# A change to a kernel

A Trainium2 kernel in raw Bass. Each change is traced through the code before it is run; then its result is given, and at the end why.

## The inputs

From the reference program:

~~~python
kernel_name = 'mk_decoder_postln_d1_seqx_r4_3ec612'
~~~

The reference program's inputs, by name, type and shape:

~~~text
x: float32 [8, 256, 256]
ctx_1024: float32 [8, 256, 256]
L0_attn_w_qkv: float32 [256, 768]
L0_attn_b_qkv: float32 [768]
L0_attn_w_proj: float32 [256, 256]
L0_attn_b_proj: float32 [256]
L0_xattn_Wq: float32 [256, 256]
L0_xattn_Wk: float32 [256, 256]
L0_xattn_Wv: float32 [256, 256]
L0_xattn_gru_wih: float32 [768, 256]
L0_xattn_gru_whh: float32 [768, 256]
L0_xattn_gru_bih: float32 [768]
L0_xattn_gru_bhh: float32 [768]
L0_xattn_slot_norm_w: float32 [256]
L0_xattn_input_norm_w: float32 [256]
L0_ffn_expert_sel: float32 [16, 256]
L0_ffn_keys: float32 [16, 256, 64]
L0_ffn_values: float32 [16, 64, 256]
L0_ffn_route_scale: float32 [1]
~~~

## The kernel

This version passes the check below. Parts that the changes do not touch are left out, as marked.

~~~python
from contextlib import ExitStack
import concourse.bass as bass
from concourse import mybir
F32, F32R, BF16 = mybir.dt.float32, mybir.dt.float32r, mybir.dt.bfloat16
ALU = mybir.AluOpType
ACT = mybir.ActivationFunctionType
AX = mybir.AxisListType
B, T, D = 8, 256, 256
P = 128
H, DH = 16, 16
NT = T // P
NC = D // P
# ... lines 13 to 16 left out
PAIRS = B // 2
LN_EPS, RMS_EPS = 1e-5, 1e-6
MASKED = -1e30
HI, LO = 0, 1
PASSES = ((HI, HI), (HI, LO), (LO, HI))
UNITS = 2 * ITERS
SQ = 384
ATTN_LINKS = 2 * 3
CROSS_LINKS = UNITS * 4 + 2 * 2
# ... lines 26 to 29 left out
def due(per, i, k, back=0, step=1):
    return (i * per + (1 - back) * per + k) * step
def decoder_layer(nc, x, ctx_in, w_qkv, b_qkv, w_proj, b_proj, wq, wk, wv, wih, whh, bih, bhh,
                  slot_w, input_w, expert_sel, keys, values, route_scale, out):
    stack = ExitStack()
    with stack:
        def sb(name, shape, dt=F32, where=stack):
            return where.enter_context(nc.sbuf_tensor(name, shape, dt))
# ... lines 38 to 40 left out
        passed = sem("passed")
        def event(name, per, step=1):
            events.append((sem(name), per * step))
            return events[-1][0]
# ... lines 45 to 49 left out
        half_neg = sb("half_neg", [P, 2])
        wqkv_hl = sb("wqkv_hl", [P, 2, NC, G3], F32R)
        wproj_hl = sb("wproj_hl", [P, 2, NC, D], F32R)
        qk_w_hl = sb("qk_w_hl", [P, 2, NC, D], F32R)
        v_w_hl = sb("v_w_hl", [P, 2, NC, G3], F32R)
# ... lines 55 to 64 left out
        slot_col = sb("slot_col", [P, NC])
# ... lines 66 to 68 left out
        x1T = sb("x1T", [P, NC, B * T])
# ... lines 70 to 108 left out
        s2 = ExitStack()
        c_in = sb("c_in", [P, 2, NT, D], where=s2)
        junk = sb("junk", [P, 2, NT, D], where=s2)
# ... lines 112 to 117 stand in the diff
        slots = sb("slots", [P, 2, NC, T], where=s2)
        slots_hl = sb("slots_hl", [P, 2, 2, NC, T], F32R, where=s2)
        sq = sb("sq", [P, NC, T], where=s2)
        s_ms = sb("s_ms", [P, 2, NT], where=s2)
        s_rs = sb("s_rs", [P, 2, NT], where=s2)
        rs_bc = sb("rs_bc", [P, 2, T], where=s2)
        attn = sb("attn", [P, 2, NT, T], where=s2)
        attn_hl = sb("attn_hl", [P, 2, 2, NT, T], F32R, where=s2)
        s_max = sb("s_max", [P, 2, NT], where=s2)
        s_sum = sb("s_sum", [P, 2, NT], where=s2)
        s_inv = sb("s_inv", [P, 2, NT], where=s2)
        tot = sb("tot", [P, T], where=s2)
        inv_tot = sb("inv_tot", [P, T], where=s2)
# ... lines 131 to 134 left out
        stats2 = sb("stats2", [P, NT, 6], where=s2)
        mv2 = sb("mv2", [P, NT, 2], where=s2)
        std2 = sb("std2", [P, 2, NT], where=s2)
# ... lines 138 to 159 left out
        def halves(b):
            return bank[b][:, :].rearrange("p (a n) -> p a n", a=2)
# ... lines 162 to 182 left out
        yn_ok, y_hi, y_lo = event("yn_ok", 2), event("y_hi", 2), event("y_lo", 2)
        pr_mm, u1_ok = event("pr_mm", 2), event("u1_ok", 2)
# ... lines 185 to 191 stand in the diff
        sl_ok, sl_hi, sl_lo = event("sl_ok", 8), event("sl_hi", 6), event("sl_lo", 6)
        sq_ok, sqs_ok = event("sq_ok", UNITS), event("sqs_ok", UNITS)
# ... lines 194 to 201 left out
        uu_ok, uT_mm = event("uu_ok", 2), event("uT_mm", 2)
        var2, rstd2, x2_ok = event("var2", 2), event("rstd2", 2), event("x2_ok", 2)
# ... lines 204 to 212 left out
        attn_chain, cross_chain, expert_chain = sem("attn_chain"), sem("cross_chain"), sem("expert_chain")
# ... lines 214 to 221 left out
        for j in range(2):
            for hp in range(H // 2 + 2):
# ... lines 224 to 230 left out
                        jobs1.append((("pT", n), 6 + e, (pT_even, pT_odd)[e], 16, n // 2 + 1))
                if hp == 2:
# ... lines 233 to 242 stand in the diff
            return [(("r", u), 4, r_ok, UNITS, u + 1), (("z", u), 5, zt_ok, UNITS, u + 1), (("hn", u), 6, g_ok, UNITS, u + 1),
# ... lines 244 to 253 stand in the diff
        EXPERT_ORDER += [("tT", 0), ("tT", 1), ("o", 0), ("o", 1)]
        jobs3 = []
        for name, n in EXPERT_ORDER:
            b, signal, per = {"tT": (n, tT_lo, 2), "lg": (2, lg_ok, 2), "lT": (0, lx_ok, 2), "gT": (1 - n, gT_lo, 2),
                              "h": (4 + n % 2, h_relu, 8), "gb": (6 + n % 2, h_ok, 8), "o": (2 + n, u3_ok, 2)}[name]
            jobs3.append(((name, n), b, signal, per, n + 1 + (per if name == "tT" else 0)))
        def bank_free(jobs, i, key):
            at = [job[0] for job in jobs].index(key)
            b = jobs[at][1]
            before = [job for job in jobs[:at] if job[1] == b]
            last = [job for job in jobs if job[1] == b][-1]
            _, _, signal, per, k = before[-1] if before else last
            return b, signal, due(per, i, k, back=0 if before else 1)
        def split3(pe, dst, left, right, first, last):
            for n, (a, b) in enumerate(PASSES):
                mm = pe.matmul(dst, left(a), right(b), start=first and n == 0, stop=last and n == 2,
                               skip_group_check=True)
            return mm
        def transpose4(pe, b, src):
            for c in range(2):
# ... lines 274 to 279 stand in the diff
        @block.sync
        def _(sp):
            for signal, count in events:
                sp.sem_inc(signal, count)
# ... lines 284 to 309 left out
            with sp.Fori(0, PAIRS) as i:
# ... lines 311 to 314 left out
                for j in range(2):
# ... lines 316 to 319 left out
                    for strip in range(4):
                        if j:
                            sp.wait_ge(s_mm, due(32, i, 4 * (strip + 1)))
                            sp.sem_inc(passed, 1)
                        else:
                            sp.wait_ge(s_mm, due(32, i, 16 + 4 * (strip + 1), back=1))
                            sp.sem_inc(passed, 1)
                        rows_in = slice(32 * strip, 32 * strip + 32)
                        for quad, part in enumerate((HI, LO, HI)):
                            sp.dma_start(f32(k_op[32 * quad:32 * quad + 32, :, :]).rearrange("p (c s) t -> p c s t", s=4)[:, :, strip, :],
                                         f32(k_hl[rows_in, j, part, :, :])).then_inc(ops_in[strip], 16)
                        for quad, part in enumerate((HI, HI, LO)):
# ... lines 332 to 334 left out
            sp.wait_ge(done[1], 4)
            with sp.Fori(0, PAIRS) as i:
# ... lines 337 to 342 stand in the diff
                for j in range(2):
                    sp.wait_ge(y_ok, due(2, i, j + 1))
                    sp.sem_inc(passed, 1)
                    sp.dma_start(out[i * 2 + j, :, :].rearrange("(t p) d -> p t d", p=P), y_out[:, j, :, :]).then_inc(stored[j], 16)
            for j in range(2):
                sp.wait_ge(stored[j], 16 * (PAIRS + 1))
        @block.gpsimd
        def _(pool):
# ... lines 351 to 371 left out
            with pool.Fori(0, PAIRS) as i:
# ... lines 373 to 380 left out
                for j in range(2):
                    pool.wait_ge(v_ok, due(2, i, j + 1))
                    if j:
                        pool.wait_ge(pv_mm, due(32, i, 16))
                        pool.sem_inc(passed, 1)
                    else:
                        pool.wait_ge(pv_mm, due(32, i, 32, back=1))
                        pool.sem_inc(passed, 1)
                    for t in range(NT):
                        for c in range(NC):
                            dst = v_pad[:, t, 8 * c:8 * c + 8, :].rearrange("p h n -> p (h n)")
                            diag = bass.AP(tensor=dst.tensor, offset=dst.offset,
                                           ap=[list(dst.ap[0]), [P + DH, 8], [1, DH]])
                            r = pool.tensor_tensor(diag, v_sb[:, j, t, c * P:(c + 1) * P].rearrange("p (h d) -> p h d", d=DH),
                                                   bv_row[:, c * P:(c + 1) * P].rearrange("p (h d) -> p h d", d=DH), ALU.add)
                    r.then_inc(vp_ok, 1)
                    pool.wait_ge(y_hi, due(2, i, j + 1))
                    pool.tensor_tensor(y_hl[:, LO, :, :], yn[:, :, :], f32(y_hl[:, HI, :, :]), ALU.subtract).then_inc(y_lo, 1)
# ... lines 399 to 413 stand in the diff
                    pool.tensor_tensor(s_rs[:, j, :], s_ms[:, j, :], half_neg[:, :], ALU.pow).then_inc(rs_ok, 1)
                def attn_lo(u):
                    j = u % 2
                    pool.wait_ge(at_hi, due(UNITS, i, u + 1))
                    pool.tensor_tensor(attn_hl[:, j, LO, :, :], attn[:, j, :, :],
                                                    f32(attn_hl[:, j, HI, :, :]), ALU.subtract).then_inc(at_lo, 1)
                norm(0)
                for u in range(UNITS):
# ... lines 422 to 424 left out
                    if u < UNITS - 2:
                        j = u % 2
# ... lines 427 to 434 stand in the diff
            pool.memset(f32(gateT_hl[:, :, :]), 0.0).then_inc(consts, 1)
            pool.memset(prb[:, :, NE:], -1.0).then_inc(consts, 1)
# ... lines 437 to 443 left out
            with pool.Fori(0, PAIRS) as i:
                for j in range(2):
                    for g in range(4):
                        n = 4 * j + g
                        pool.wait_ge(h_hi, due(8, i, n + 1))
                        pool.tensor_tensor(hid_hl[:, j, LO, 2 * g:2 * g + 2, :], hid[:, g, :, :],
                                                       f32(hid_hl[:, j, HI, 2 * g:2 * g + 2, :]), ALU.subtract).then_inc(h_lo, 1)
# ... lines 451 to 453 left out
        def _(act):
            def copy(dst, src, **kw):
                return act.activation(dst, src, ACT.Copy, **kw)
# ... lines 457 to 465 left out
            with act.Fori(0, PAIRS) as i:
# ... lines 467 to 487 left out
                for j in range(2):
# ... lines 489 to 496 left out
                    for hp in range(H // 2 + 1):
                        if hp < H // 2:
                            for qt in range(NT):
                                n = 16 * j + 2 * hp + qt
                                lo, size = (0, P) if qt == 0 else (P, 2 * P)
                                act.wait_ge(max_ok, due(32, i, n + 1))
                                at = 16 * j + 2 * hp - 2
                                if at >= 2:
                                    act.wait_ge(pT_mm, due(32, i, at))
                                else:
                                    act.wait_ge(pT_mm, due(32, i, 32 + at, back=1))
                                for e in range(2):
                                    r = act.activation(prob[:, hp % 2, e, lo:lo + size], halves(4 + qt)[:, e, 0:size],
                                                       ACT.Exp, bias=neg_max[:, hp, qt, e:e + 1],
                                                       accum_out=row_sum[:, qt, head(2 * hp + e):head(2 * hp + e) + 1])
# ... lines 512 to 515 left out
                    copy(inv_bc[:, :, :], halves(1)).then_inc(ib_ok, 1)
                    act.wait_ge(yn_ok, due(2, i, j + 1))
                    copy(y_hl[:, HI, :, :], yn[:, :, :]).then_inc(y_hi, 1)
                    act.wait_ge(x1T_mm, due(2, i, j + 1))
# ... lines 520 to 548 stand in the diff
                    if u:
                        act.wait_ge(sqs_ok, due(UNITS, i, u))
                    else:
                        act.wait_ge(sqs_ok, due(UNITS, i, UNITS, back=1))
                    act.activation(sq[:, :, :], slots[:, j, :, :], ACT.Square).then_inc(sq_ok, 1)
                def scale(u):
                    act.wait_ge(rb_mm, due(UNITS, i, u + 1))
                    copy(rs_bc[:, u % 2, :], bank[1][:, 0:T]).then_inc(rb_ok, 1)
                def soft(u):
                    j = u % 2
                    act.wait_ge(smax_ok, due(UNITS, i, u + 1))
                    for t in range(NT):
                        r = act.activation(attn[:, j, t, :], attn[:, j, t, :], ACT.Exp, bias=s_max[:, j, t:t + 1],
                                           accum_out=s_sum[:, j, t:t + 1])
# ... lines 563 to 581 left out
                def slots_hi(u):
                    j = u % 2
                    if u < UNITS - 2:
                        act.wait_ge(sl_ok, due(8, i, 2 + u + 1))
                        copy(slots_hl[:, j, HI, :, :], slots[:, j, :, :]).then_inc(sl_hi, 1)
                start(0)
                scale(0)
# ... lines 589 to 591 left out
                for u in range(UNITS):
                    if u + 1 < UNITS:
                        scale(u + 1)
                    reset_gate(u)
                    if u + 1 < UNITS:
                        soft(u + 1)
                    gates(u)
# ... lines 599 to 606 stand in the diff
                act.wait_ge(tT_mm, due(2, i, j + 1, back=1))
                copy(x2f[:, j, :, :], x2[:, bass.ds(i * (2 * NT) + j * NT, NT), :]).then_inc(xf_ok, 1)
            def text_hi(i, j):
                act.wait_ge(tT_mm, due(2, i, j + 1))
                act.wait_ge(h_mm, due(8, i, 4 * j + 4, back=1))
                copy(x2T_hl[:, j, HI, :, :], halves(j)).then_inc(tT_hi, 1)
            def experts(i, last):
                def exp_logits(j):
# ... lines 615 to 617 left out
                    else:
                        act.wait_ge(gt_ok, due(2, i, 2, back=1))
                    act.activation(prb[:, :, 0:NE], bank[0][:, 0:NT * NE].rearrange("p (t e) -> p t e", t=NT),
                                   ACT.Exp, scale=-1.0).then_inc(lx_ok, 1)
# ... lines 622 to 668 left out
        def _(dve):
            def sub_hi(dst, src, hi):
                return dve.tensor_tensor(dst, src, f32(hi), ALU.subtract)
            prep = [0]
            def step(ins):
# ... lines 674 to 733 left out
            def layer_norm(i, chain, per, src, stats, mv, std, var, rstd, k, result, ok):
                for t in range(NT):
                    ins = dve.bn_stats(stats[:, t, :], src(t))
                ins.then_inc(chain, 1)
                dve.wait_ge(chain, i * per + next_link())
                dve.sem_inc(passed, 1)
                for t in range(NT):
                    ins = dve.bn_aggr(mv[:, t, :], stats[:, t, :])
                ins.then_inc(chain, 1)
                dve.wait_ge(chain, i * per + next_link())
                dve.tensor_scalar(std[:, 0, :], mv[:, :, 1], LN_EPS, None, ALU.add).then_inc(var, 1)
                dve.wait_ge(rstd, due(2, i, k))
                for t in range(NT):
                    ins = dve.tensor_scalar(result(t), src(t), mv[:, t, 0:1], std[:, 1, t:t + 1], ALU.subtract, ALU.mult)
                ins.then_inc(ok, 1)
            with dve.Fori(0, PAIRS) as i:
# ... lines 750 to 776 left out
                for j in range(2):
# ... lines 778 to 785 left out
                    for hp in range(H // 2 + 1):
                        if hp < H // 2:
                            for qt in range(NT):
                                n = 16 * j + 2 * hp + qt
                                dve.wait_ge(s_mm, due(32, i, n + 1))
                                size = P if qt == 0 else 2 * P
# ... lines 792 to 804 left out
                    dve.tensor_tensor(yn[:, :, :], halves(3), inv_bc[:, :, :], ALU.mult).then_inc(yn_ok, 1)
                    dve.wait_ge(pr_mm, due(2, i, j + 1))
                    dve.wait_ge(xr_ok, due(2, i, j + 1))
                    dve.tensor_tensor(u1[:, :, :], halves(2), xr[:, j, :, :], ALU.add).then_inc(u1_ok, 1)
                    dve.wait_ge(u1_ok, due(2, i, j + 1))
                    layer_norm(i, attn_chain, ATTN_LINKS, lambda t: u1[:, t, :], stats1, mv1, std1, var1, rstd1, j + 1,
                               lambda t: u1[:, t, :], x1_ok)
# ... lines 812 to 839 stand in the diff
                def mean_square(u):
                    j = u % 2
                    dve.wait_ge(ss_mm, due(UNITS, i, u + 1))
                    dve.tensor_scalar(s_ms[:, j, :], bank[0][:, 0:NT], RMS_EPS, None, ALU.add).then_inc(ms_ok, 1)
                def soft(u):
# ... lines 845 to 852 stand in the diff
                def soft_sum(u):
                    j = u % 2
                    dve.wait_ge(e_ok, due(UNITS, i, u + 1))
                    dve.reciprocal(s_inv[:, j, :], s_sum[:, j, :]).then_inc(z_ok, 1)
                def totals(u):
                    dve.wait_ge(tt_mm, due(UNITS, i, u + 1))
                    dve.tensor_scalar(tot[:, :], bank[2][:, 0:T], RMS_EPS, None, ALU.add).then_inc(tt_ok, 1)
                    dve.wait_ge(tt_ok, due(UNITS, i, u + 1))
                    dve.reciprocal(inv_tot[:, :], tot[:, :]).then_inc(cross_chain, 1)
                def weights(u):
                    j = u % 2
                    dve.wait_ge(cross_chain, i * CROSS_LINKS + next_link())
# ... lines 865 to 868 left out
                def reset_gate(u):
                    dve.wait_ge(r_ok, due(UNITS, i, u + 1))
                    dve.tensor_scalar(gate_r[:, :, :], gate_r[:, :, :], 0.5, 0.5, ALU.mult, ALU.add).then_inc(cross_chain, 1)
                    dve.wait_ge(cross_chain, i * CROSS_LINKS + next_link())
                    dve.wait_ge(hn_mm, due(UNITS, i, u + 1))
                    for c in range(NC):
                        r = dve.scalar_tensor_tensor(gate_r[:, c, :], halves(6)[:, c, :], bhh_col[:, 2 * NC + c:2 * NC + c + 1],
                                                     gate_r[:, c, :], ALU.add, ALU.mult)
                    r.then_inc(g_ok, 1)
                def gates(u):
# ... lines 879 to 881 left out
                    dve.tensor_tensor(gate_r[:, :, :], halves(7), gate_r[:, :, :], ALU.add).then_inc(np_ok, 1)
                    dve.wait_ge(n_ok, due(UNITS, i, u + 1))
                    dve.tensor_tensor(diff[:, :, :], slots[:, j, :, :], cand[:, :, :], ALU.subtract).then_inc(cross_chain, 1)
                    dve.wait_ge(cross_chain, i * CROSS_LINKS + next_link())
                    dve.wait_ge(zt_ok, due(UNITS, i, u + 1))
# ... lines 887 to 892 stand in the diff
                    if u < UNITS:
                        totals(u)
# ... lines 895 to 903 left out
                for u in range(UNITS):
                    if u + 1 < UNITS:
                        soft(u + 1)
                    reset_gate(u)
                    if u + 1 < UNITS:
# ... lines 909 to 923 stand in the diff
                dve.wait_ge(tT_hi, due(2, i, j + 1))
                sub_hi(x2T_hl[:, j, LO, :, :], halves(j), x2T_hl[:, j, HI, :, :]).then_inc(tT_lo, 1)
            def experts(i, last):
# ... lines 927 to 930 left out
                def route(j):
                    dve.wait_ge(lx_ok, due(2, i, j + 1))
                    dve.tensor_scalar(prb[:, :, 0:NE], prb[:, :, 0:NE], 1.0, None, ALU.add).then_inc(expert_chain, 1)
# ... lines 934 to 936 left out
                    dve.sem_inc(passed, 1)
# ... lines 938 to 995 left out
        def _(pe):
# ... lines 997 to 1022 left out
            with pe.Fori(0, PAIRS) as i:
                for j in range(2):
# ... lines 1025 to 1038 left out
                    b, read, count = bank_free(jobs1, i, ("v", j))
# ... lines 1040 to 1045 left out
                for j in range(2):
                    for hp in range(H // 2 + 2):
                        if hp < H // 2:
# ... lines 1049 to 1051 left out
                            for qt in range(NT):
                                n = 16 * j + 2 * hp + qt
                                b, read, count = bank_free(jobs1, i, ("s", n))
# ... lines 1055 to 1061 left out
                        if 1 <= hp <= H // 2:
                            for e in range(2):
                                h = 2 * (hp - 1) + e
                                n = 16 * j + h
                                b, read, count = bank_free(jobs1, i, ("pT", n))
# ... lines 1067 to 1071 left out
                        if hp >= 2:
                            if hp == 2:
                                b, read, count = bank_free(jobs1, i, ("y", j))
# ... lines 1075 to 1084 left out
                    b, read, count = bank_free(jobs1, i, ("ib", j))
# ... lines 1086 to 1092 left out
                    b, read, count = bank_free(jobs1, i, ("pr", j))
                    pe.wait_ge(read, count)
                    pe.wait_ge(y_lo, due(2, i, j + 1))
                    for t in range(NT):
                        for c in range(NC):
                            mm = split3(pe, halves(b)[:, t, :], lambda a: y_hl[:, a, c, t * P:(t + 1) * P],
                                        lambda a: wproj_hl[:, a, c, :], c == 0, c == 1)
                    mm.then_inc(pr_mm, 1)
                    b, read, count = bank_free(jobs1, i, ("x1T", j))
                    pe.wait_ge(read, count)
                    pe.wait_ge(x1_ok, due(2, i, j + 1))
# ... lines 1104 to 1132 stand in the diff
                    pe.wait_ge(read, count)
                    pe.wait_ge(sqs_ok, due(UNITS, i, u + 1))
                    for t in range(NT):
                        mm = pe.matmul(bank[b][:, t:t + 1], sq[:, 0, t * P:(t + 1) * P], mean_col[:, :], start=True, stop=True)
                    mm.then_inc(ss_mm, 1)
                    b, read, count = bank_free(jobs2, i, ("sc", u))
                    pe.wait_ge(read, count)
                    pe.wait_ge(sl_lo, due(6, i, u + 1))
                    pe.wait_ge(kT_lo, due(2, i, j + 1))
                    for t in range(NT):
                        for c in range(NC):
                            mm = split3(pe, halves(b)[:, t, :], lambda a: kT_hl[:, j, a, c, t * P:(t + 1) * P],
                                        lambda a: slots_hl[:, j, a, c, :], c == 0, c == 1)
                    mm.then_inc(sc_mm, 1)
                    b, read, count = bank_free(jobs2, i, ("rb", u))
# ... lines 1148 to 1153 left out
                def state(u):
                    j = u % 2
                    for n, name in enumerate(("r", "z", "hn")):
                        b, read, count = bank_free(jobs2, i, (name, u))
                        pe.wait_ge(read, count)
                        for m in range(NC):
                            cols = slice(n * D + m * P, n * D + (m + 1) * P)
                            for c in range(NC):
                                mm = split3(pe, halves(b)[:, m, :], lambda a: whhT_hl[:, a, c, cols],
                                            lambda a: slots_hl[:, j, a, c, :], m == 0 and c == 0, False)
                    mm.then_inc(hn_mm, 1)
                def totals(u):
                    j = u % 2
                    b, read, count = bank_free(jobs2, i, ("tt", u))
                    pe.wait_ge(read, count)
                    pe.wait_ge(z_ok, due(UNITS, i, u + 1))
                    for t in range(NT):
                        mm = pe.matmul(bank[b][:, 0:T], s_inv[:, j, t:t + 1].to_broadcast([P, P]), attn[:, j, t, :],
                                       start=t == 0, stop=t == 1)
                    mm.then_inc(tt_mm, 1)
# ... lines 1174 to 1179 stand in the diff
                            pe.wait_ge(read, count)
                        for m in range(NC):
                            for t in range(NT):
                                r, q = divmod(n * D + m * P, D)
# ... lines 1184 to 1190 stand in the diff
                for u in range(UNITS):
# ... lines 1192 to 1205 stand in the diff
                transpose4(pe, j, lambda t, c: x2f[:, j, t, c * P:(c + 1) * P]).then_inc(tT_mm, 1)
            def experts(i, last):
                for name, n in EXPERT_ORDER:
                    if name == "tT" and last:
                        continue
                    b, read, count = bank_free(jobs3, i, (name, n))
                    pe.wait_ge(read, count)
                    j = n // 4 if name in ("h", "gb") else n
                    g = n % 4
                    if name == "tT":
                        pe.wait_ge(xf_ok, due(2, i, 2 + j + 1))
                        text(j)
# ... lines 1218 to 1279 left out
~~~

## The check

Each version is built for the chip and then run in the instruction-level simulator with its race detector on. The run must end, and the outputs must be finite and agree with the reference within bounds. A version can fail by a data race, a semaphore race, a deadlock, NaN or inf, wrong values, a read of memory that it has not written, or a refusal by the build. The simulator fills memory that was never written with NaN and refuses most reads of bytes that still belong to an earlier tile.

## Change 1, to the kernel above

~~~diff
--- before.py
+++ after.py
@@ -112,6 +112,7 @@
         c_ss = sb("c_ss", [P, 2, NT], where=s2)
         c_ms = sb("c_ms", [P, 2, NT], where=s2)
         c_rs = sb("c_rs", [P, 2, NT], where=s2)
+        c_now = sb("c_now", [P, 2, NT], where=s2)
         cT_hl = sb("cT_hl", [P, 2, NC, T], F32R, where=s2)
         kT_hl = sb("kT_hl", [P, 2, 2, NC, T], F32R, where=s2)
         vg_hl = sb("vg_hl", [P, 2, 2, 6, D], F32R, where=s2)
@@ -185,7 +186,7 @@
         var1, rstd1, x1_ok = event("var1", 2), event("rstd1", 2), event("x1_ok", 2)
         x1T_mm, x1T_ok = event("x1T_mm", 2), event("x1T_ok", 2)
         c_arr = [event(f"c_arr{j}", 1, 16) for j in range(2)]
-        c_sq, c_mean, c_rstd, c_ok = event("c_sq", 2), event("c_mean", 2), event("c_rstd", 2), event("c_ok", 2)
+        c_sq, c_mean, c_rstd, c_kept = event("c_sq", 2), event("c_mean", 2), event("c_rstd", 2), event("c_kept", 1)
         cT_mm, cT_hi, cT_lo = event("cT_mm", 2), event("cT_hi", 2), event("cT_lo", 2)
         kT_mm, kT_hi, kT_lo = event("kT_mm", 2), event("kT_hi", 2), event("kT_lo", 2)
         vg_mm, vg_hi, vg_lo = event("vg_mm", 6), event("vg_hi", 6), event("vg_lo", 6)
@@ -233,10 +234,10 @@
                     jobs1.append((("y", j), 3, yn_ok, 2, j + 1))
             jobs1 += [(("ib", j), 1, ib_ok, 2, j + 1), (("pr", j), 2, u1_ok, 2, j + 1),
                       (("x1T", j), 0, x1T_ok, 2, j + 1)]
-        jobs2 = []
-        for j in range(2):
-            jobs2 += [(("cT", j), 0, cT_lo, 2, j + 1), (("kT", j), 1, kT_lo, 2, j + 1)]
-            jobs2 += [(("vg", 3 * j + g), 4 + g, vg_lo, 6, 3 * j + g + 1) for g in range(3)]
+        def context(j):
+            cT, kT, *vg = ((0, 1, 3, 2, 0), (0, 3, 2, 4, 5))[j]
+            jobs = [(("cT", j), cT, cT_lo, 2, 2 + j + 1), (("kT", j), kT, kT_lo, 2, 2 + j + 1)]
+            return jobs + [(("vg", 3 * j + g), vg[g], vg_lo, 6, 6 + 3 * j + g + 1) for g in range(3)]
         def front(u):
             return [(("ss", u), 0, ms_ok, UNITS, u + 1), (("sc", u), 3, sc_ok, UNITS, u + 1), (("rb", u), 1, rb_ok, UNITS, u + 1)]
         def mid(u):
@@ -244,10 +245,14 @@
                     (("tt", u), 2, tt_ok, UNITS, u + 1)]
         def back(u):
             return [(("xn", u), 7, np_ok, UNITS, u + 1)]
-        jobs2 += front(0) + mid(0)
+        jobs2 = front(0) + mid(0)
         for u in range(UNITS):
-            jobs2 += (front(u + 1) if u + 1 < UNITS else []) + back(u) + (mid(u + 1) if u + 1 < UNITS else [])
-        jobs2 += [(("uT", j), j, x2_ok, 2, j + 1) for j in range(2)]
+            jobs2 += (front(u + 1) if u + 1 < UNITS else []) + back(u)
+            jobs2 += context(0)[:1] if u == 4 else []
+            jobs2 += mid(u + 1) if u + 1 < UNITS else []
+            jobs2 += context(0)[1:] + [(("uT", 0), 1, x2_ok, 2, 1)] if u == 4 else []
+        jobs2 += context(1) + [(("uT", 1), 6, x2_ok, 2, 2)]
+        BANK2 = {job[0]: job[1] for job in jobs2}
         EXPERT_ORDER = [("lg", 0), ("h", 0), ("h", 1), ("lT", 0), ("lg", 1), ("h", 2), ("gT", 0), ("h", 3),
                         ("gb", 0), ("lT", 1), ("gb", 1), ("h", 4), ("gb", 2), ("gT", 1), ("gb", 3),
                         ("h", 5), ("gb", 4), ("h", 6), ("gb", 5), ("h", 7), ("gb", 6), ("gb", 7)]
@@ -274,6 +279,7 @@
                 for t in range(2):
                     mm = pe.transpose(halves(b)[:, c, t * P:(t + 1) * P], src(t, c), ident[:, :])
             return mm
+        VG_ROWS = (((0, 2, 0),), ((0, 1, 0), (1, 1, 1)), ((0, 2, 1),))
         def f32(ap):
             return ap.bitcast(F32)
         block = stack.enter_context(nc.Block())
@@ -337,6 +343,8 @@
                 for j in range(2):
                     sp.wait_ge(cT_mm, due(2, i, j + 1, back=1))
                     sp.sem_inc(passed, 1)
+                    sp.wait_ge(c_sq, due(2, i, j + 1, back=1))
+                    sp.sem_inc(passed, 1)
                     sp.dma_start(c_in[:, j, :, :], ctx_in[i * 2 + j, :, :].rearrange("(t p) d -> p t d", p=P)).then_inc(c_arr[j], 16)
             sp.wait_ge(done[2], 4)
             with sp.Fori(0, PAIRS) as i:
@@ -399,15 +407,16 @@
                     rstd(i, var1, rstd1, std1, j + 1, j)
             pool.drain().then_inc(done[1], 1)
             pool.wait_ge(done[1], 4)
-            with pool.Fori(0, PAIRS) as i:
+            def context_scale(r):
+                for j in range(2):
+                    pool.wait_ge(c_mean, due(2, r, 2 + j + 1))
+                    pool.tensor_tensor(c_rs[:, j, :], c_ms[:, j, :], half_neg[:, :], ALU.pow).then_inc(c_rstd, 1)
+            def cross(i, last):
                 for j in range(2):
                     pool.wait_ge(sl_hi, due(6, i, j + 1))
                     pool.wait_ge(sl_ok, due(8, i, j + 1))
                     pool.tensor_tensor(slots_hl[:, j, LO, :, :], slots[:, j, :, :],
                                                     f32(slots_hl[:, j, HI, :, :]), ALU.subtract).then_inc(sl_lo, 1)
-                for j in range(2):
-                    pool.wait_ge(c_mean, due(2, i, j + 1))
-                    pool.tensor_tensor(c_rs[:, j, :], c_ms[:, j, :], half_neg[:, :], ALU.pow).then_inc(c_rstd, 1)
                 def norm(u):
                     j = u % 2
                     pool.wait_ge(ms_ok, due(UNITS, i, u + 1))
@@ -427,8 +436,14 @@
                         pool.wait_ge(sl_hi, due(6, i, 2 + u + 1))
                         pool.tensor_tensor(slots_hl[:, j, LO, :, :], slots[:, j, :, :],
                                                         f32(slots_hl[:, j, HI, :, :]), ALU.subtract).then_inc(sl_lo, 1)
+                    if u == 3 and not last:
+                        context_scale(i)
                 for j in range(2):
                     rstd(i, var2, rstd2, std2, j + 1, j)
+            context_scale(-1)
+            with pool.Fori(0, PAIRS - 1) as i:
+                cross(i, False)
+            cross(PAIRS - 1, True)
             pool.drain().then_inc(done[2], 1)
             pool.wait_ge(done[2], 4)
             pool.memset(spread32[:, :, :], 0.0).then_inc(consts, 1)
@@ -520,29 +535,33 @@
                     copy(x1T[:, :, bass.ds(i * (2 * T) + j * T, T)], halves(0)).then_inc(x1T_ok, 1)
             act.drain().then_inc(done[1], 1)
             act.wait_ge(done[1], 4)
-            with act.Fori(0, PAIRS) as i:
+            def context_squares(r):
+                for j in range(2):
+                    act.wait_ge(c_arr[j], due(1, r, 2, step=16))
+                    for t in range(NT):
+                        ins = act.activation(junk[:, j, t, :], c_in[:, j, t, :], ACT.Square, accum_out=c_ss[:, j, t:t + 1])
+                    ins.then_inc(c_sq, 1)
+            def text_hi(r, j):
+                act.wait_ge(cT_mm, due(2, r, 2 + j + 1))
+                act.wait_ge(vg_mm, due(6, r, 6 + 3 * j))
+                copy(cT_hl[:, HI, :, :], halves(BANK2["cT", j])).then_inc(cT_hi, 1)
+            def context_hi(r, j):
+                act.wait_ge(kT_mm, due(2, r, 2 + j + 1))
+                for c in range(NC):
+                    ins = act.activation(kT_hl[:, j, HI, c, :], halves(BANK2["kT", j])[:, c, :], ACT.Identity, scale=slot_col[:, c:c + 1])
+                ins.then_inc(kT_hi, 1)
+                act.wait_ge(c_rstd, due(2, r, 2 + j + 1))
+                for g in range(3):
+                    act.wait_ge(vg_mm, due(6, r, 6 + 3 * j + g + 1))
+                    for first, size, t in VG_ROWS[g]:
+                        ins = act.activation(vg_hl[:, j, HI, 2 * g + first:2 * g + first + size, :],
+                                             halves(BANK2["vg", 3 * j + g])[:, first:first + size, :],
+                                             ACT.Identity, scale=c_rs[:, j, t:t + 1])
+                    ins.then_inc(vg_hi, 1)
+            def cross(i, last):
                 for j in range(2):
                     act.wait_ge(hn_mm, due(UNITS, i, 5 + j, back=1))
                     copy(slots_hl[:, j, HI, :, :], x1T[:, :, bass.ds(i * (2 * T) + j * T, T)]).then_inc(sl_hi, 1)
-                for j in range(2):
-                    act.wait_ge(c_arr[j], due(1, i, 1, step=16))
-                    for t in range(NT):
-                        r = act.activation(junk[:, j, t, :], c_in[:, j, t, :], ACT.Square, accum_out=c_ss[:, j, t:t + 1])
-                    r.then_inc(c_sq, 1)
-                for j in range(2):
-                    act.wait_ge(cT_mm, due(2, i, j + 1))
-                    if j:
-                        act.wait_ge(vg_mm, due(6, i, 3))
-                    else:
-                        act.wait_ge(vg_mm, due(6, i, 6, back=1))
-                    copy(cT_hl[:, HI, :, :], halves(0)).then_inc(cT_hi, 1)
-                    act.wait_ge(kT_mm, due(2, i, j + 1))
-                    for c in range(NC):
-                        r = act.activation(kT_hl[:, j, HI, c, :], halves(1)[:, c, :], ACT.Identity, scale=slot_col[:, c:c + 1])
-                    r.then_inc(kT_hi, 1)
-                    for g in range(3):
-                        act.wait_ge(vg_mm, due(6, i, 3 * j + g + 1))
-                        copy(vg_hl[:, j, HI, 2 * g:2 * g + 2, :], halves(4 + g)).then_inc(vg_hi, 1)
                 def start(u):
                     j = u % 2
                     act.wait_ge(sl_ok, due(8, i, u + 1))
@@ -599,8 +618,23 @@
                     if u + 2 < UNITS:
                         start(u + 2)
                     slots_hi(u)
+                    if u == 3 and not last:
+                        context_squares(i)
                     if u + 1 < UNITS:
                         attn_hi(u + 1)
+                    if u == 4 and not last:
+                        text_hi(i, 0)
+                        context_hi(i, 0)
+                if not last:
+                    text_hi(i, 1)
+                    context_hi(i, 1)
+            context_squares(-1)
+            for j in range(2):
+                text_hi(-1, j)
+                context_hi(-1, j)
+            with act.Fori(0, PAIRS - 1) as i:
+                cross(i, False)
+            cross(PAIRS - 1, True)
             act.drain().then_inc(done[2], 1)
             act.wait_ge(done[2], 4)
             def text(i, j):
@@ -812,28 +846,33 @@
                 assert links[0] == ATTN_LINKS
             dve.drain().then_inc(done[1], 1)
             dve.wait_ge(done[1], 4)
-            with dve.Fori(0, PAIRS) as i:
+            def context_mean(r):
+                for j in range(2):
+                    dve.wait_ge(c_sq, due(2, r, 2 + j + 1))
+                    dve.tensor_scalar(c_ms[:, j, :], c_ss[:, j, :], 1.0 / D, RMS_EPS, ALU.mult, ALU.add).then_inc(c_mean, 1)
+            def text_lo(r, j):
+                dve.wait_ge(cT_hi, due(2, r, 2 + j + 1))
+                sub_hi(cT_hl[:, LO, :, :], halves(BANK2["cT", j]), cT_hl[:, HI, :, :]).then_inc(cT_lo, 1)
+            def context_lo(r, j):
+                dve.wait_ge(kT_hi, due(2, r, 2 + j + 1))
+                for c in range(NC):
+                    ins = dve.scalar_tensor_tensor(kT_hl[:, j, LO, c, :], halves(BANK2["kT", j])[:, c, :], slot_col[:, c:c + 1],
+                                                   f32(kT_hl[:, j, HI, c, :]), ALU.mult, ALU.subtract)
+                ins.then_inc(kT_lo, 1)
+                for g in range(3):
+                    dve.wait_ge(vg_hi, due(6, r, 6 + 3 * j + g + 1))
+                    for first, size, t in VG_ROWS[g]:
+                        ins = dve.scalar_tensor_tensor(vg_hl[:, j, LO, 2 * g + first:2 * g + first + size, :],
+                                                       halves(BANK2["vg", 3 * j + g])[:, first:first + size, :], c_rs[:, j, t:t + 1],
+                                                       f32(vg_hl[:, j, HI, 2 * g + first:2 * g + first + size, :]), ALU.mult, ALU.subtract)
+                    ins.then_inc(vg_lo, 1)
+            def cross(i, last):
                 links[0] = 0
                 for j in range(2):
+                    dve.wait_ge(uT_mm, due(2, i, j + 1, back=1))
                     dve.tensor_copy(slots[:, j, :, :], x1T[:, :, bass.ds(i * (2 * T) + j * T, T)]).then_inc(sl_ok, 1)
-                for j in range(2):
-                    dve.wait_ge(c_sq, due(2, i, j + 1))
-                    dve.tensor_scalar(c_ms[:, j, :], c_ss[:, j, :], 1.0 / D, RMS_EPS, ALU.mult, ALU.add).then_inc(c_mean, 1)
-                    dve.wait_ge(c_rstd, due(2, i, j + 1))
-                    for t in range(NT):
-                        r = dve.tensor_scalar(c_in[:, j, t, :], c_in[:, j, t, :], c_rs[:, j, t:t + 1], None, ALU.mult)
-                    r.then_inc(c_ok, 1)
-                for j in range(2):
-                    dve.wait_ge(cT_hi, due(2, i, j + 1))
-                    sub_hi(cT_hl[:, LO, :, :], halves(0), cT_hl[:, HI, :, :]).then_inc(cT_lo, 1)
-                    dve.wait_ge(kT_hi, due(2, i, j + 1))
-                    for c in range(NC):
-                        r = dve.scalar_tensor_tensor(kT_hl[:, j, LO, c, :], halves(1)[:, c, :], slot_col[:, c:c + 1],
-                                                     f32(kT_hl[:, j, HI, c, :]), ALU.mult, ALU.subtract)
-                    r.then_inc(kT_lo, 1)
-                    for g in range(3):
-                        dve.wait_ge(vg_hi, due(6, i, 3 * j + g + 1))
-                        sub_hi(vg_hl[:, j, LO, 2 * g:2 * g + 2, :], halves(4 + g), vg_hl[:, j, HI, 2 * g:2 * g + 2, :]).then_inc(vg_lo, 1)
+                dve.wait_ge(c_rstd, due(2, i, 2))
+                dve.tensor_copy(c_now[:, :, :], c_rs[:, :, :]).then_inc(c_kept, 1)
                 def start(u):
                     dve.wait_ge(sq_ok, due(UNITS, i, u + 1))
                     dve.tensor_tensor(sq[:, 0, :], sq[:, 0, :], sq[:, 1, :], ALU.add).then_inc(sqs_ok, 1)
@@ -845,8 +884,10 @@
                     j = u % 2
                     dve.wait_ge(sc_mm, due(UNITS, i, u + 1))
                     dve.wait_ge(rb_ok, due(UNITS, i, u + 1))
-                    for t in range(NT):
-                        r = dve.tensor_tensor(attn[:, j, t, :], halves(3)[:, t, :], rs_bc[:, j, :], ALU.mult)
+                    dve.wait_ge(c_kept, due(1, i, 1))
+                    for t in range(NT):
+                        r = dve.scalar_tensor_tensor(attn[:, j, t, :], halves(3)[:, t, :], c_now[:, j, t:t + 1], rs_bc[:, j, :],
+                                                     ALU.mult, ALU.mult)
                     r.then_inc(sc_ok, 1)
                     dve.wait_ge(sc_ok, due(UNITS, i, u + 1))
                     dve.tensor_reduce(s_max[:, j, :], attn[:, j, :, :], AX.X, ALU.max, negate=True).then_inc(smax_ok, 1)
@@ -887,6 +928,10 @@
                     dve.scalar_tensor_tensor(diff[:, :, :], gate_z[:, :, :], 1.0, diff[:, :, :], ALU.add, ALU.mult).then_inc(cross_chain, 1)
                     dve.wait_ge(cross_chain, i * CROSS_LINKS + next_link())
                     dve.scalar_tensor_tensor(slots[:, j, :, :], diff[:, :, :], 0.5, cand[:, :, :], ALU.mult, ALU.add).then_inc(sl_ok, 1)
+                def residual(j):
+                    dve.wait_ge(sl_ok, due(8, i, 7 + j))
+                    dve.tensor_tensor(slots[:, j, :, :], slots[:, j, :, :],
+                                      x1T[:, :, bass.ds(i * (2 * T) + j * T, T)], ALU.add).then_inc(uu_ok, 1)
                 def between(u):
                     if u + 1 < UNITS:
                         start(u + 1)
@@ -909,15 +954,29 @@
                         soft_sum(u + 1)
                     gates(u)
                     between(u + 1)
-                for j in range(2):
-                    dve.wait_ge(sl_ok, due(8, i, 7 + j))
-                    dve.tensor_tensor(slots[:, j, :, :], slots[:, j, :, :],
-                                                   x1T[:, :, bass.ds(i * (2 * T) + j * T, T)], ALU.add).then_inc(uu_ok, 1)
+                    if u == 3 and not last:
+                        context_mean(i)
+                    if u == 4:
+                        residual(0)
+                        if not last:
+                            text_lo(i, 0)
+                            context_lo(i, 0)
+                residual(1)
+                if not last:
+                    text_lo(i, 1)
+                    context_lo(i, 1)
                 for j in range(2):
                     dve.wait_ge(uT_mm, due(2, i, j + 1))
-                    layer_norm(i, cross_chain, CROSS_LINKS, lambda t: halves(j)[:, t, :], stats2, mv2, std2, var2, rstd2, j + 1,
+                    layer_norm(i, cross_chain, CROSS_LINKS, lambda t: halves(BANK2["uT", j])[:, t, :], stats2, mv2, std2, var2, rstd2, j + 1,
                                lambda t: x2[:, bass.ds(i * (2 * NT) + j * NT + t, 1), :], x2_ok)
                 assert links[0] == CROSS_LINKS
+            context_mean(-1)
+            for j in range(2):
+                text_lo(-1, j)
+                context_lo(-1, j)
+            with dve.Fori(0, PAIRS - 1) as i:
+                cross(i, False)
+            cross(PAIRS - 1, True)
             dve.drain().then_inc(done[2], 1)
             dve.wait_ge(done[2], 4)
             def text_lo(i, j):
@@ -1104,29 +1163,31 @@
                     transpose4(pe, b, lambda t, c: u1[:, t, c * P:(c + 1) * P]).then_inc(x1T_mm, 1)
             pe.drain().then_inc(done[1], 1)
             pe.wait_ge(done[1], 4)
-            with pe.Fori(0, PAIRS) as i:
-                for j in range(2):
-                    b, read, count = bank_free(jobs2, i, ("cT", j))
+            def context_text(r, j):
+                b, read, count = bank_free(jobs2, r, ("cT", j))
+                pe.wait_ge(read, count)
+                pe.wait_ge(c_arr[j], due(1, r, 2, step=16))
+                transpose4(pe, b, lambda t, c: c_in[:, j, t, c * P:(c + 1) * P]).then_inc(cT_mm, 1)
+            def context_keys(r, j):
+                pe.wait_ge(cT_lo, due(2, r, 2 + j + 1))
+                b, read, count = bank_free(jobs2, r, ("kT", j))
+                pe.wait_ge(read, count)
+                for m in range(NC):
+                    for c in range(NC):
+                        mm = split3(pe, halves(b)[:, m, :], lambda a: qk_w_hl[:, a, c, m * P:(m + 1) * P],
+                                    lambda a: cT_hl[:, a, c, :], c == 0, c == 1)
+                mm.then_inc(kT_mm, 1)
+            def context_values(r, j):
+                for g in range(3):
+                    b, read, count = bank_free(jobs2, r, ("vg", 3 * j + g))
                     pe.wait_ge(read, count)
-                    pe.wait_ge(c_ok, due(2, i, j + 1))
-                    transpose4(pe, 0, lambda t, c: c_in[:, j, t, c * P:(c + 1) * P]).then_inc(cT_mm, 1)
-                    pe.wait_ge(cT_lo, due(2, i, j + 1))
-                    b, read, count = bank_free(jobs2, i, ("kT", j))
-                    pe.wait_ge(read, count)
-                    for m in range(NC):
+                    for half in range(2):
+                        t, blk = divmod(2 * g + half, 3)
                         for c in range(NC):
-                            mm = split3(pe, halves(b)[:, m, :], lambda a: qk_w_hl[:, a, c, m * P:(m + 1) * P],
-                                        lambda a: cT_hl[:, a, c, :], c == 0, c == 1)
-                    mm.then_inc(kT_mm, 1)
-                    for g in range(3):
-                        b, read, count = bank_free(jobs2, i, ("vg", 3 * j + g))
-                        pe.wait_ge(read, count)
-                        for half in range(2):
-                            t, blk = divmod(2 * g + half, 3)
-                            for c in range(NC):
-                                mm = split3(pe, halves(b)[:, half, :], lambda a: cT_hl[:, a, c, t * P:(t + 1) * P],
-                                            lambda a: v_w_hl[:, a, c, blk * D:(blk + 1) * D], c == 0, c == 1)
-                        mm.then_inc(vg_mm, 1)
+                            mm = split3(pe, halves(b)[:, half, :], lambda a: cT_hl[:, a, c, t * P:(t + 1) * P],
+                                        lambda a: v_w_hl[:, a, c, blk * D:(blk + 1) * D], c == 0, c == 1)
+                    mm.then_inc(vg_mm, 1)
+            def cross(i, last):
                 def start(u):
                     j = u % 2
                     b, read, count = bank_free(jobs2, i, ("ss", u))
@@ -1174,6 +1235,7 @@
                 def inputs(u):
                     j = u % 2
                     pe.wait_ge(at_lo, due(UNITS, i, u + 1))
+                    pe.wait_ge(vg_lo, due(6, i, 3 * j + 3))
                     for n, b, ev in ((0, 4, r_mm), (2, 7, xn_mm), (1, 5, z_mm)):
                         if n == 2:
                             b, read, count = bank_free(jobs2, i, ("xn", u))
@@ -1184,7 +1246,11 @@
                                 mm = split3(pe, halves(b)[:, m, :], lambda a: vg_hl[:, j, a, 3 * t + r, q:q + P],
                                             lambda a: attn_hl[:, j, a, t, :], n == 2 and m == 0 and t == 0, True)
                         mm.then_inc(ev, 1)
-                pe.wait_ge(vg_lo, due(6, i, 6))
+                def text(j):
+                    b, read, count = bank_free(jobs2, i, ("uT", j))
+                    pe.wait_ge(read, count)
+                    pe.wait_ge(uu_ok, due(2, i, j + 1))
+                    transpose4(pe, b, lambda c, t: slots[:, j, c, t * P:(t + 1) * P]).then_inc(uT_mm, 1)
                 start(0)
                 state(0)
                 totals(0)
@@ -1192,14 +1258,28 @@
                     if u + 1 < UNITS:
                         start(u + 1)
                     inputs(u)
+                    if u == 4 and not last:
+                        context_text(i, 0)
                     if u + 1 < UNITS:
                         totals(u + 1)
                         state(u + 1)
-                for j in range(2):
-                    b, read, count = bank_free(jobs2, i, ("uT", j))
-                    pe.wait_ge(read, count)
-                    pe.wait_ge(uu_ok, due(2, i, j + 1))
-                    transpose4(pe, b, lambda c, t: slots[:, j, c, t * P:(t + 1) * P]).then_inc(uT_mm, 1)
+                    if u == 4:
+                        if not last:
+                            context_keys(i, 0)
+                            context_values(i, 0)
+                        text(0)
+                if not last:
+                    context_text(i, 1)
+                    context_keys(i, 1)
+                    context_values(i, 1)
+                text(1)
+            for j in range(2):
+                context_text(-1, j)
+                context_keys(-1, j)
+                context_values(-1, j)
+            with pe.Fori(0, PAIRS - 1) as i:
+                cross(i, False)
+            cross(PAIRS - 1, True)
             pe.drain().then_inc(done[2], 1)
             pe.wait_ge(done[2], 4)
             def text(j):
~~~

### Trace

1. Hunks in order.
   - `c_now` is added to SBUF.
   - `c_ok` becomes `c_kept`, per 1.
   - `jobs2` is rebuilt. `context(j)` gives cT/kT/vg banks 0,1,3,2,0 for j=0 and 0,3,2,4,5 for j=1. uT0 moves to bank 1 and uT1 to bank 6. `BANK2` is new.
   - `VG_ROWS` is added.
   - SP also waits on `c_sq` before reloading `c_in`.
   - Pool, ACT, DVE and PE: context work becomes functions with argument r. It runs once at r=-1 and then inside `cross(i, last)`, for the next pair. The loop covers PAIRS-1 trips, and one peeled call has last=True.
   - The scaling by `c_rs` moves from `c_in` to the scores (through `c_now`) and to the vg evacuation.
   - ACT `text_hi`/`context_hi` and DVE `text_lo`/`context_lo` follow `BANK2`. `residual(j)` is split out, with j=0 after u=4.
   - PE: the vg wait moves into `inputs`, and `text(0)` moves to u=4.

2. Counting convention. `due(per, i, k)` is i·per + per + k, and SP starts each event at per. For kT_lo (per 2), k=2+j+1 and r=-1 give 3 and 4, which are the two increments of the prologue. Trip 0 gives 5 and 6; trip 2 gives 9 and 10. `c_arr` uses `due(1, r, 2, step=16)`, so r=-1 gives 32, which is the initial 16 plus one DMA. These agree.

3. SP reload. Are `c_in` bytes overwritten while read? Pair 0 waits `cT_mm >= 1`, met by the initial 2. Pair 1, j=0 waits `cT_mm >= 3` and `c_sq >= 3`, so both the transpose and the squares of pair 0 have finished. The two `wait_ge` lines cover both readers.

4. Arithmetic. Is the deferred scaling equal? The partition of `halves(3)[:, t, :]` is a context token, and `c_now[:, j, t:t + 1]` is that token's factor. For vg, half index 2g+half is split by `divmod(…, 3)`: g=0 is t=0 twice, g=1 is t=0 then t=1, g=2 is t=1 twice. `VG_ROWS` states exactly this. The operands are legal: one PSUM tensor input per VectorE instruction, with the [P,1] scalar and the other tensor in SBUF. The Trainium skill's PSUM page allows VectorE one PSUM tensor input.

5. `c_now`. It is written by `dve.tensor_copy(c_now…)` after `c_rstd >= due(2, i, 2)`, which is 4 at i=0, i.e. both prologue increments. `soft` waits `c_kept`, so the read on the same engine follows completion. Pool rewrites `c_rs` only after `c_mean` of u=3, issued by DVE after softs that waited on `c_kept`; the copy is complete by then.

6. WAR on context buffers. `vg_hl[:, 0]` is rewritten by ACT after `vg_mm` of the new pair, which PE issues after `inputs(4)`, the last reader of j=0. `kT_hl[:, 0]` follows `start(4)` in the same way. The skill's tensor page states that matmuls complete in program order, so these waits suffice. `cT_hl` HI waits `vg_mm` at `6 + 3 * j`, the end of the previous reading group. For `c_ss`, ACT has waited `c_rstd` of the earlier pair before squaring again.

7. `residual(0)` waits `sl_ok` at 7, which is 2+5 increments, the write of unit 4. `slots_hi` runs only for u<4, so no later reader of the state remains except `text(0)`, which waits `uu_ok`. The next trip's copy into `slots` waits `uT_mm` with back=1. Ordered.

8. `bank_free` in the prologue, r=-1.
   - cT0 (bank 0) follows ss5: `ms_ok >= 6`, initial.
   - kT0 (bank 1) follows rb5: initial.
   - vg0 and vg1 follow sc5 and tt5: initial.
   - vg2 (bank 0) follows cT0: `cT_lo >= 3`, produced.
   - cT1 follows vg2: `vg_lo >= 9`, which is 6+3, produced.
   - kT1 (bank 3) follows vg0, vg3 (bank 2) follows vg1, vg4 and vg5 follow r5 and z5.

   The prologue runs.

9. `bank_free` at the first jobs of a trip. ss0 has no earlier bank-0 job, so the last one, cT1, with k=4 and back=1 gives 2i+4: 4 at i=0, 10 at i=3. sc0 follows kT1 likewise, and rb0 follows uT0 with `x2_ok >= 2i+1`. All are reachable.

10. Middle trip, i=1. PE at u=4 does `inputs(4)`, `context_text`, totals and state of unit 5, keys, values, `text(0)`. DVE does `between(5)`, `residual(0)`, `text_lo`, `context_lo`, so cT_lo, kT_lo and vg_lo arrive. ACT does `attn_hi(5)` and then `text_hi`. uT0 on bank 1 has as predecessor the nearest earlier bank-1 job, ("kT", 0): `kT_lo`, k=3, so 1·2+2+3=7. The supply is 2 initial, 2 prologue, 2 from trip 0, and this trip's j=0: 7. It passes.

11. Last trip, i=3, last=True. Which context jobs does a retained job wait on? `jobs2` is built once, and `bank_free` takes no `last`. For uT0, `before` holds rb0…rb5 and then ("kT", 0), since the list reads `context(0)[1:] + [(("uT", 0), 1, …)]` and kT of context(0) has bank 1. So `text(0)` issues `pe.wait_ge(kT_lo, due(2, 3, 3))`, which is 6+2+3=11.

12. Supply of `kT_lo` at that point. There are 2 initial from SP; 2 from `context_lo(-1, j)`; and 2 in each of the trips 0, 1, 2, for 6. The total is 10. In the peeled call `context_lo` stands under `if not last`, so nothing raises it to 11. PAIRS is 8 // 2 = 4, and the pre-increment is one per for each event. The printed incrementer of `kT_lo` is `ins.then_inc(kT_lo, 1)` in `context_lo` only. PE stays at this wait for ever.

13. Consequences and other retained jobs. `text(0)` stands before `inputs(5)` in PE's stream, so unit 5's `r_mm`, `z_mm` and `xn_mm` never come. ACT stops on the reset gate of unit 5, DVE on `r_ok`, Pool on `var2`, and none of these reaches `done[2]`. So uT0 is the one bad wait.

14. Weighing. Waits, banks, buffer reuse and arithmetic of the prologue and trips 0 to 2 trace cleanly, so no earlier race or wrong value is expected. The wait for `kT_lo >= 11` against a supply of 10 holds on every schedule. The forecast is a hang in the peeled last pair.

Verdict before the run: it deadlocks (chance of passing: 4 in 100).

### Result

The version deadlocked.

~~~text
DeadlockException: Deadlock detected!
simulate(): machine quiescent with 14 timeline(s) still parked — deadlock:
  The program has branches, so an instruction said to be still to come may never run.
  Core 0: PE is stuck at I-5342 (EventSemaphore, just before kernel.py:280): kT_lo (Sem164) is 10 and must be >= 11. Everything found on this core that adds to it has run; DVE I-2435 (TensorScalarPtr, kernel.py:859) is the last in program order.
  Core 0: ACT is stuck at I-1363 (Activation, kernel.py:590): r_mm (Sem188) is 29 and must be >= 30. PE I-536
~~~

## Trying a fix

Steps 11 and 12 found this fault: PE's parked wait, `kT_lo` at 10 against 11, is the `("uT", 0)` wait of `text(0)` in the peeled pair. ACT's `r_mm` at 29 against 30 is unit 5, behind it; the message is cut after that.

~~~diff
--- before.py
+++ after.py
@@ -1248,5 +1248,6 @@
                         mm.then_inc(ev, 1)
                 def text(j):
-                    b, read, count = bank_free(jobs2, i, ("uT", j))
+                    jobs = [job for job in jobs2 if not last or job[0][0] not in ("cT", "kT", "vg")]
+                    b, read, count = bank_free(jobs, i, ("uT", j))
                     pe.wait_ge(read, count)
                     pe.wait_ge(uu_ok, due(2, i, j + 1))
~~~

With `last` set, `("uT", 0)` follows `("rb", 5)`: `rb_ok` must reach 6·3+6+6 = 30, and ACT's `scale(5)` supplies it before unit 5's gates. `("uT", 1)` still follows `("hn", 5)`. First jobs of the peeled pair keep the full list, since trip 2 did run the context. Trips 0 to 2 are unchanged. What remains is the unrun tail: a hidden race there, or a wrong value, which only the final comparison shows. Chance of passing: 90 in 100.

The patched version passed the check.

The pass confirms that `("uT", 0)` was the one wait left unsupplied and that no fault in the peeled pair's tail was hidden behind it; on a chip it was not run. The patch cures the fault: `text(0)` waits for the last real user of bank 1 in that pair. Nothing of the change is given up, and the printed lines show no second place to mend. The forecast's 30 takes `UNITS` as 6, which rests on the left-out `ITERS`.

## Why change 1 failed

The rule: a wait at least for a count needs that many increments on the path that runs, and a count taken from a static job list is reached only where the jobs whose increments it counts do run; jobs on the list that the count does not include may be skipped. It comes from the code's arithmetic and the message. Before the change each trip ran all of `jobs2`, and the two uT jobs followed `ss` and `rb` jobs. A chip would hang too (not run): the Trainium skill's page on debugging hangs names unsatisfiable semaphore waits as a cause.

The trace in hindsight. The forecast was right. Steps 11 and 12 decided it, and the message bears out both the count and the supply. Step 13's account of ACT agrees with the message's `r_mm` line. Its Pool stop at `var2` is not in the printed part of the message and passes over left-out lines of Pool's loop. The value 6 for `UNITS` rests on left-out `ITERS`, though the per counts of `sl_ok` and `sl_hi` fit it. Step 13's claim that uT0 is the one bad wait is borne out by the patched version, where only the wait for uT0 in the last pair changes.

To carry over. When a trip of a software-pipelined loop is peeled and skips jobs, check each remaining job whose wait count comes from a static job list: its predecessor may be a skipped job whose increments never come.
